# A change to a kernel

A Trainium2 kernel in Tile. Each change is traced through the code before it is run; then its result is given, and at the end why.

## The inputs

From the reference program:

~~~python
kernel_name = 'mk_adaln_attn_ffn_d2_seqx_r8_2f8465'
~~~

The reference program's inputs, by name, type and shape:

~~~text
x: float32 [16, 128, 128]
itok_B_0_7: int32 [16]
fside_Bx2_0: float32 [16, 2]
condB_angle: float32 [16]
condB_zX: float32 [16]
condB_zY: float32 [16]
condB_zR: float32 [16]
itok_B_0_2: int32 [16]
L0_cond_weight: float32 [8, 128, 128]
L0_cond_bias: float32 [8, 128]
L0_attn_W_key: float32 [16, 128, 64]
L0_attn_W_query: float32 [16, 128, 64]
L0_attn_W_values: float32 [16, 128, 64]
L0_attn_W_output: float32 [16, 64, 128]
L0_attn_Bias_key: float32 [16, 64]
L0_attn_Bias_query: float32 [16, 64]
L0_attn_Bias_values: float32 [16, 64]
L0_attn_Bias_output: float32 [128]
L0_ffn_Wqkv: float32 [6, 128, 3072]
L0_ffn_q_scale: float32 [6, 64]
L0_ffn_k_scale: float32 [6, 64]
L0_ffn_Wo: float32 [6, 1024, 128]
L0_ffn_ln_g: float32 [6, 128]
L0_ffn_ln_b: float32 [6, 128]
L0_ffn_W1: float32 [6, 128, 682]
L0_ffn_b1: float32 [6, 682]
L0_ffn_W2: float32 [6, 341, 128]
L0_ffn_b2: float32 [6, 128]
L1_attn_Wq: float32 [128, 128]
L1_attn_Wk: float32 [128, 128]
L1_attn_Wv: float32 [128, 256]
L1_attn_Wg: float32 [128, 256]
L1_attn_Wgk1: float32 [128, 16]
L1_attn_Wgk2: float32 [16, 128]
L1_attn_bgk2: float32 [128]
L1_attn_Wo: float32 [256, 128]
L1_attn_rms_w: float32 [64]
L1_cond2_expert_wi: float32 [4, 128, 512]
L1_cond2_expert_wo: float32 [4, 512, 128]
L1_cond2_share_wi: float32 [3, 128, 512]
L1_cond2_share_wo: float32 [3, 512, 128]
L1_cond2_gate_vecs: float32 [3, 4]
L1_cond2_gate_w1: float32 [512, 128]
L1_cond2_gate_w2: float32 [128, 4]
L1_ffn_Wg: float32 [128, 8]
L1_ffn_bg: float32 [8]
L1_ffn_W1: float32 [8, 128, 128]
L1_ffn_b1: float32 [8, 128]
L1_ffn_W2: float32 [8, 128, 128]
L1_ffn_b2: float32 [8, 128]
~~~

## The kernel

This version passes the check below. Parts that the changes do not touch are left out, as marked.

~~~python
# ... lines 1 to 4 stand in the diff
from concourse.masks import make_identity
from concourse._compat import with_exitstack
F32 = mybir.dt.float32
I32 = mybir.dt.int32
U32 = mybir.dt.uint32
AF = mybir.ActivationFunctionType
ALU = mybir.AluOpType
AX = mybir.AxisListType
P = 128
B = 16
EPS_MASK = 1e-10
class Ctx:
    def __init__(self, ctx, tc, a):
# ... lines 18 to 26 stand in the diff
        make_identity(nc, self.ident)
        self.ones = c.tile([1, P], F32, name="ones")
        nc.vector.memset(self.ones, 1.0)
        self.pidx = c.tile([P, 1], F32, name="pidx")
        nc.gpsimd.iota(
# ... lines 32 to 37 stand in the diff
def rsqrt(s, pool, dst, src, floor=None, mul=1.0, add=0.0):
    nc = s.nc
    shape = list(src.shape)
    v = pool.tile(shape, F32, name="rsq_v")
    nc.vector.tensor_scalar(v, src, mul, add, ALU.mult, ALU.add)
    if floor is not None:
        nc.vector.tensor_scalar(v, v, floor, None, ALU.max)
    bits = pool.tile(shape, I32, name="rsq_i")
    nc.vector.tensor_scalar(bits, v.bitcast(I32), 1, None, ALU.logical_shift_right)
    y = pool.tile(shape, I32, name="rsq_y")
    nc.vector.tensor_scalar(y, bits, -1.0, float(0x5F3759DF), ALU.mult, ALU.add)
    y = y.bitcast(F32)
    t = pool.tile(shape, F32, name="rsq_t")
    for k in range(3):
        nc.vector.scalar_tensor_tensor(t, y, -0.5, y, ALU.mult, ALU.mult)
        nc.vector.tensor_tensor(t, t, v, ALU.mult)
        o = dst if k == 2 else y
        nc.vector.scalar_tensor_tensor(o, t, 1.5, y, ALU.add, ALU.mult)
def stage_attn0(s, xres):
    tc, nc, a = s.tc, s.nc, s.a
    with ExitStack() as ctx:
        wp = ctx.enter_context(tc.tile_pool(name="a0_w", bufs=1))
        big = ctx.enter_context(tc.tile_pool(name="a0_big", bufs=2))
        p3 = ctx.enter_context(tc.tile_pool(name="a0_p3", bufs=3))
        sm = ctx.enter_context(tc.tile_pool(name="a0_sm", bufs=4))
        tok = wp.tile([P, B], I32, name="tok")
        nc.sync.dma_start(out=tok, in_=a["tok7"].partition_broadcast(P))
        tokf = wp.tile([P, B], F32, name="tokf")
        nc.vector.tensor_copy(tokf, tok)
        rows = wp.tile([P, B], U32, name="rows")
        nc.vector.tensor_scalar(rows, tokf, 128.0, s.pidx[:, 0:1], ALU.mult, ALU.add)
        onehot = wp.tile([8, B], F32, name="onehot")
        nc.vector.tensor_scalar(onehot, tokf[0:8], s.pidx[0:8, 0:1], None, ALU.is_equal)
        xT = wp.tile([P, B, P], F32, name="xT")
        nc.sync.dma_start(out=xT, in_=a["xT"])
# ... lines 73 to 75 left out
        for b in range(B):
            w = wp.tile([P, P], F32, name=f"wcond{b}")
            nc.gpsimd.indirect_dma_start(
                out=w, out_offset=None, in_=a["c0_wT"],
                in_offset=bass.IndirectOffsetOnAxis(ap=rows[:, b : b + 1], axis=0),
                bounds_check=8 * P - 1,
            )
            wcond.append(w)
# ... lines 84 to 89 left out
        wo = wp.tile([P, 8, P], F32, name="wo")
        nc.scalar.dma_start(out=wo, in_=a["a0_wo"].rearrange("(c p) e -> p c e", p=P))
# ... lines 92 to 99 left out
        late = wp.tile([P, 512], I32, name="late")
        nc.sync.dma_start(out=late, in_=a["k_late"])
        pb = s.ps()
        nc.tensor.matmul(pb[:, 0:B], cbias, onehot, start=True, stop=True)
        biasT = wp.tile([P, B], F32, name="biasT")
        nc.vector.tensor_copy(biasT, pb[:, 0:B])
# ... lines 106 to 119 left out
        for g in range(4):
# ... lines 121 to 123 left out
            for pr in range(8):
                pq = s.ps(1)
# ... lines 126 to 132 left out
            for i in range(4):
                b = 4 * g + i
                v = p3.tile([P, 1024], F32, name="v")
                for hf in range(2):
                    pv = s.ps(1)
                    cols = slice(hf * 512, hf * 512 + 512)
# ... lines 139 to 141 left out
                oT = p3.tile([P, 8, P], F32, name="oT")
                for half in range(2):
                    po = s.ps()
                    for r in (0, 64):
                        sc = s.ps()
                        for j in range(4):
                            pr = 4 * half + j
                            cols = slice(i * P, i * P + P)
# ... lines 150 to 157 left out
                        pT, _ = softmax4(s, p3, sm, sc)
                        for j in range(4):
                            hd = 8 * half + 2 * j + r // 64
# ... lines 161 to 170 left out
                pout = s.ps()
# ... lines 172 to 177 left out
def softmax4(s, p3, sm, sc, after=None):
    nc = s.nc
    sc3 = sc.rearrange("p (h k) -> p h k", h=4)
    nm = sm.tile([P, 4], F32, name="nm")
    nc.vector.tensor_reduce(nm, sc3, AX.X, ALU.max, negate=True)
    pe = p3.tile([P, 4, P], F32, name="pe")
    den = sm.tile([P, 4], F32, name="den")
    with ExitStack() as order:
        if after is not None:
            order.enter_context(s.tc.issue_after(after.ins))
        for h in range(4):
            last = nc.scalar.activation(
                pe[:, h, :], sc3[:, h, :], AF.Exp, bias=nm[:, h : h + 1],
                accum_out=den[:, h : h + 1],
            )
    rden = sm.tile([P, 4], F32, name="rden")
    nc.vector.reciprocal(rden, den)
    nc.vector.tensor_tensor(pe, pe, rden.unsqueeze(2).to_broadcast([P, 4, P]), ALU.mult)
    pt = s.ps()
    for h in range(4):
        nc.tensor.transpose(pt[:, h * P : (h + 1) * P], pe[:, h, :], s.ident)
    pT = p3.tile([P, 4, P], F32, name="pT")
    nc.scalar.copy(pT.rearrange("p h k -> p (h k)"), pt)
    return pT, last
# ... lines 202 to 204 left out
def stage_warp(s, xres, xw):
    tc, nc, a = s.tc, s.nc, s.a
    kap = 127.0 / 128.0
    with ExitStack() as ctx:
        wp = ctx.enter_context(tc.tile_pool(name="wa_w", bufs=1))
        p2 = ctx.enter_context(tc.tile_pool(name="wa_p2", bufs=2))
# ... lines 211 to 214 left out
        nc.sync.dma_start(out=dx, in_=a["fsideT"].partition_broadcast(P))
# ... lines 216 to 220 left out
        nc.vector.tensor_scalar(turns, turns, ROUND, None, ALU.add)
        nc.vector.tensor_scalar(turns, turns, ROUND, None, ALU.subtract)
        for part in TWO_PI_PARTS:
            nc.vector.scalar_tensor_tensor(th, turns, -part, th, ALU.mult, ALU.add)
# ... lines 225 to 227 left out
        nc.vector.tensor_scalar(quarter, quarter, 1.5707963267948966, None, ALU.add)
# ... lines 229 to 237 left out
        nc.vector.tensor_scalar(off, dx, kap, 63.5, ALU.mult, ALU.add)
# ... lines 239 to 246 left out
        row = table("row", [P, 4, P], [[32, 4], [0, P]], -64)
        rem = table("rem", [P, 32], [[1, 32]], 0)
        col = col.rearrange("p g j -> p (g j)")
        row = row.rearrange("p g j -> p (g j)")
        nidx = wp.tile([P, 1], F32, name="nidx")
        nc.vector.tensor_scalar(nidx, s.pidx, -1.0, None, ALU.mult)
        for b in range(B):
            at = slice(b, b + 1)
            base, step = [], []
            for k, (cj, ci) in enumerate(((kc, nks), (ks, kc))):
                t = p2.tile([P, 512], F32, name=f"base{k}")
                nc.vector.tensor_scalar(t, col, cj[:, at], off[:, k, at], ALU.mult, ALU.add)
                nc.vector.scalar_tensor_tensor(t, row, ci[:, at], t, ALU.mult, ALU.add)
                base.append(t)
                u = p2.tile([P, 32], F32, name=f"step{k}")
                nc.vector.tensor_scalar(u, rem, ci[:, at], nidx[:, 0:1], ALU.mult, ALU.add)
                step.append(u)
            acc = s.ps()
            for r in range(32):
                hats = []
                for k in range(2):
                    h = p4.tile([P, 512], F32, name=f"hat{k}")
                    shift = step[k][:, r : r + 1]
                    if k == 0:
                        nc.scalar.activation(h, base[k], AF.Abs, bias=shift)
                        nc.scalar.activation(h, h, AF.Relu, bias=1.0, scale=-1.0)
                    else:
                        nc.vector.tensor_scalar(h, base[k], shift, None, ALU.add)
                        nc.vector.scalar_tensor_tensor(h, h, -1.0, h, ALU.mult, ALU.min)
                        nc.scalar.activation(h, h, AF.Relu, bias=1.0)
                    hats.append(h)
                pt = s.ps(1)
                nc.tensor.matmul(pt, xres[:, b, :], hats[0], start=True, stop=True)
                prod = p4.tile([P, 512], F32, name="prod")
                nc.vector.tensor_tensor(prod, pt, hats[1], ALU.mult)
                for g in range(4):
                    nc.tensor.matmul(
                        acc[32 * g : 32 * g + 32, 0:P],
                        sel[:, 31 - r : 63 - r],
                        prod[:, g * P : (g + 1) * P],
                        start=(r == 0),
# ... lines 288 to 520 stand in the diff
    return t
def stage_gla(s, xres):
    tc, nc, a = s.tc, s.nc, s.a
    with ExitStack() as ctx:
        wp = ctx.enter_context(tc.tile_pool(name="gl_w", bufs=1))
        p2 = ctx.enter_context(tc.tile_pool(name="gl_p2", bufs=2))
        p4 = ctx.enter_context(tc.tile_pool(name="gl_p4", bufs=4))
        sm = ctx.enter_context(tc.tile_pool(name="gl_sm", bufs=4))
        z = load(s, wp, "z", [P, 3, B], a["zT"].partition_broadcast(P))
        lap = load(s, wp, "lap", [P, P], a["k_lap"])
        tri = load(s, wp, "tri", [P, P], a["k_cumsum"])
        after = load(s, wp, "after", [P, 512], a["k_after"])
        wqk = load(s, wp, "wqk", [P, 2 * P], a["gl_wqk"], nc.scalar)
        wvg = load(s, wp, "wvg", [P, 512], a["gl_wvg"], nc.scalar)
        wgk1 = load(s, wp, "wgk1", [P, 16], a["gl_wgk1"])
        wgk2 = load(s, wp, "wgk2", [16, P], a["gl_wgk2"])
        bgk2 = load(s, wp, "bgk2", [1, P], a["gl_bgk2"])
        wo = load(s, wp, "wo", [P, 2, P], a["gl_wo"].rearrange("(c p) e -> p c e", p=P))
        rms = load(s, wp, "rms", [P, 64], a["gl_rms"].partition_broadcast(P))
        zero = wp.tile([P, 512], F32, name="zero")
        nc.vector.memset(zero, 0.0)
# ... lines 542 to 544 left out
        for g in range(4):
            xg = xres[:, 4 * g : 4 * g + 4, :]
            lx = p2.tile([P, 4, P], F32, name="lx")
            nc.gpsimd.tensor_tensor(
                lx[:, :, 1 : P - 1], xg[:, :, 0 : P - 2], xg[:, :, 2:P], ALU.add
            )
            for to, frm in ((0, 1), (P - 1, P - 2)):
                nc.vector.tensor_scalar(
                    lx[:, :, to : to + 1], xg[:, :, frm : frm + 1], 2.0, None, ALU.mult
                )
            flat = lambda t: t.rearrange("p i f -> p (i f)")
            nc.vector.scalar_tensor_tensor(flat(lx), flat(xg), -2.0, flat(lx), ALU.mult, ALU.add)
            py = s.ps()
            nc.tensor.matmul(py, lap, flat(xg), start=True, stop=True)
            om = p2.tile([P, 4, P], F32, name="om")
            nc.gpsimd.tensor_scalar(om, xg, -1.0, 1.0, ALU.mult, ALU.add)
            c = p2.tile([P, 4, P], F32, name="c")
            pt = s.ps(1)
            for i in range(4):
                b = 4 * g + i
                cols = slice(i * P, (i + 1) * P)
                nc.scalar.activation(c[:, i, :], py[:, cols], AF.Copy, scale=z[:, 1, b : b + 1])
                nc.vector.scalar_tensor_tensor(
                    c[:, i, :], lx[:, i, :], z[:, 0, b : b + 1], c[:, i, :], ALU.mult, ALU.add
                )
                nc.vector.scalar_tensor_tensor(
                    om[:, i, :], xg[:, i, :], z[:, 2, b : b + 1], om[:, i, :], ALU.mult, ALU.mult
                )
                nc.gpsimd.tensor_tensor(c[:, i, :], c[:, i, :], om[:, i, :], ALU.add)
                nc.tensor.transpose(pt[:, cols], c[:, i, :], s.ident)
            nc.vector.tensor_copy(cT[:, g, :], pt)
            for i in range(4):
                b = 4 * g + i
                pv = s.ps()
                nc.tensor.matmul(
                    pv, cT[:, g, i * P : (i + 1) * P], wvg, start=True, stop=True
                )
                nc.vector.tensor_copy(v[:, b, :], pv[:, 0:256])
                silu = nc.scalar.activation(gate[:, b, :], pv[:, 256:512], AF.Silu)
                nc.gpsimd.tensor_tensor(
                    gate[:, b, :].rearrange("p (h d) -> p h d", h=4),
                    gate[:, b, :].rearrange("p (h d) -> p h d", h=4),
                    rms.unsqueeze(1).to_broadcast([P, 4, 64]), ALU.mult,
                )
        with tc.issue_after(silu.ins):
            nc.scalar.preload_act_table_set("natural_log_exp_and_others")
            for g in range(4):
                gla_group(s, g, xres, cT, v, gate, wqk, wgk1, wgk2, bgk2, wo, tri, after, zero,
                          p2, p4, sm)
def gla_group(s, g, xres, cT, v, gate, wqk, wgk1, wgk2, bgk2, wo, tri, after, zero, p2, p4, sm):
    nc = s.nc
    cg = cT[:, g, :]
    pu = s.ps(1)
# ... lines 598 to 601 left out
    for i in range(4):
        cols = slice(i * P, (i + 1) * P)
# ... lines 604 to 607 left out
    nc.scalar.activation(lg, lg, AF.Exp, scale=-1.0)
    nc.scalar.activation(lg, lg, AF.Ln, bias=1.0)
    nc.vector.scalar_tensor_tensor(lg, pz, 0.0, lg, ALU.min, ALU.subtract)
    pb = s.ps(1)
    for i in range(4):
        cols = slice(i * P, (i + 1) * P)
# ... lines 614 to 619 left out
    nc.scalar.activation(e2, pb, AF.Exp, scale=-1.0)
# ... lines 621 to 625 left out
    pq = s.ps(1)
# ... lines 627 to 638 left out
    for h in range(4):
        rows = slice(32 * h, 32 * h + 32)
        pa = s.ps()
        for i in range(4):
            t0, t1, t2 = i * P, i * P + 64, i * P + P
            at = dict(start=True, stop=True)
# ... lines 645 to 651 left out
    pout = s.ps(1)
    for pair in range(2):
        po = s.ps()
# ... lines 655 to 664 left out
        sq = p2.tile([P, 8, 64], F32, name="sq")
        nc.scalar.activation(sq.rearrange("p h d -> p (h d)"), po, AF.Square)
        ss = sm.tile([P, 8], F32, name="ss")
        nc.vector.tensor_reduce(ss, sq, AX.X, ALU.add)
        r = sm.tile([P, 8], F32, name="r")
        rsqrt(s, sm, r, ss, mul=1.0 / 64, add=1e-5)
        on = p2.tile([P, 8, 64], F32, name="on")
# ... lines 672 to 676 left out
        b0 = 4 * g + 2 * pair
# ... lines 678 to 680 left out
        pt = s.ps(1)
        for k in range(4):
            cols = slice(k * P, (k + 1) * P)
            nc.tensor.transpose(pt[:, cols], onf[:, cols], s.ident)
        oT = p2.tile([P, 512], F32, name="oT")
# ... lines 686 to 696 left out
    xg = xres[:, 4 * g : 4 * g + 4, :]
    nc.vector.tensor_tensor(xg, pout.rearrange("p (i f) -> p i f", i=4), xg, ALU.add)
def stage_experts(s, xres, zT):
    tc, nc, a = s.tc, s.nc, s.a
    with ExitStack() as ctx:
        wp = ctx.enter_context(tc.tile_pool(name="me_w", bufs=1))
        we = ctx.enter_context(tc.tile_pool(name="me_e", bufs=6))
        p2 = ctx.enter_context(tc.tile_pool(name="me_p2", bufs=2))
        p3 = ctx.enter_context(tc.tile_pool(name="me_p3", bufs=3))
        sm = ctx.enter_context(tc.tile_pool(name="me_sm", bufs=1))
# ... lines 707 to 709 left out
        rows = []
# ... lines 711 to 726 left out
        pv = softmax_rows(s, sm, gvs, "gv")
# ... lines 728 to 742 left out
        for g in range(4):
            pt = s.ps(1)
            for i in range(4):
                nc.tensor.transpose(pt[:, i * P : (i + 1) * P], xres[:, 4 * g + i, :], s.ident)
            xT = p2.tile([P, 4, P], F32, name="xT")
            nc.scalar.copy(xT.rearrange("p i t -> p (i t)"), pt)
            for e in range(3):
                hT = p2.tile([P, 4, 512], F32, name="hT")
# ... lines 751 to 760 left out
                po = s.ps()
                for i in range(4):
                    cols = slice(i * P, (i + 1) * P)
# ... lines 764 to 771 left out
            po = s.ps()
            for i in range(4):
                b = 4 * g + i
                cols = slice(i * P, (i + 1) * P)
# ... lines 776 to 801 left out
        pg = s.ps()
# ... lines 803 to 825 left out
        ones = sm.tile([B, P], F32, name="ones16")
        nc.vector.memset(ones, 1.0)
        pr = s.ps()
# ... lines 829 to 833 left out
        for g in range(4):
            pt = s.ps(1)
            for i in range(4):
# ... lines 837 to 839 left out
                for c in range(1, 4):
                    nc.vector.scalar_tensor_tensor(
                        t, comps[:, b, c, :], gall[:, b, c : c + 1], t, ALU.mult, ALU.add
                    )
                nc.tensor.transpose(pt[:, i * P : (i + 1) * P], t, s.ident)
            nc.scalar.copy(zT[:, g, :], pt)
def softmax_rows(s, pool, src, name):
    nc = s.nc
    n, m = src.shape
    nm = pool.tile([n, 1], F32, name=f"{name}_nm")
    nc.vector.tensor_reduce(nm, src, AX.X, ALU.max, negate=True)
    e = pool.tile([n, m], F32, name=f"{name}_e")
    den = pool.tile([n, 1], F32, name=f"{name}_den")
    nc.scalar.activation(e, src, AF.Exp, bias=nm, accum_out=den)
    nc.vector.reciprocal(den, den)
    nc.vector.tensor_scalar(e, e, den[:, 0:1], None, ALU.mult)
    return e
def stage_top1(s, xres, zT, out):
    tc, nc, a = s.tc, s.nc, s.a
    E = 8
    with ExitStack() as ctx:
        wp = ctx.enter_context(tc.tile_pool(name="t1_w", bufs=1))
        p3 = ctx.enter_context(tc.tile_pool(name="t1_p3", bufs=3))
        wg = load(s, wp, "wg", [P, E], a["t1_wg"])
        bg = load(s, wp, "bg", [1, E], a["t1_bg"])
        w1 = load(s, wp, "w1", [P, E, P], a["t1_w1"].rearrange("e h i -> h e i"), nc.scalar)
        w2 = load(s, wp, "w2", [P, E, P], a["t1_w2"].rearrange("e i h -> i e h"), nc.scalar)
        b1 = load(s, wp, "b1", [P, E], a["t1_b1T"])
        b2 = load(s, wp, "b2", [1, E, P], a["t1_b2"])
        pl = s.ps()
        for b in range(B):
            cols = slice(b * E, (b + 1) * E)
            nc.tensor.matmul(pl[:, cols], s.ones, bg, start=True, stop=False)
            nc.tensor.matmul(
                pl[:, cols], zT[:, b // 4, (b % 4) * P : (b % 4 + 1) * P], wg,
# ... lines 875 to 886 left out
        nc.vector.tensor_reduce(top, lg, AX.X, ALU.max)
        nc.vector.tensor_tensor(hot, lg, top.unsqueeze(2).to_broadcast(full), ALU.is_equal)
        nc.vector.tensor_tensor(hot, hot, left.unsqueeze(1).to_broadcast(full), ALU.mult)
        nc.vector.tensor_reduce(top, hot, AX.X, ALU.max)
        nc.vector.tensor_tensor(hot, hot, top.unsqueeze(2).to_broadcast(full), ALU.is_equal)
        for g in range(4):
            for e in range(E):
                ph = s.ps(1)
                nc.tensor.matmul(ph, w1[:, e, :], zT[:, g, :], start=True, stop=True)
                hT = p3.tile([P, 512], F32, name="hT")
                nc.scalar.activation(hT, ph, AF.Gelu, bias=b1[:, e : e + 1])
                po = s.ps()
                for i in range(4):
                    cols = slice(i * P, (i + 1) * P)
                    nc.tensor.matmul(po[:, cols], s.ones, b2[:, e, :], start=True, stop=False)
                    nc.tensor.matmul(po[:, cols], hT[:, cols], w2[:, e, :], start=False, stop=True)
                for i in range(4):
                    b = 4 * g + i
                    nc.vector.scalar_tensor_tensor(
                        xres[:, b, :], po[:, i * P : (i + 1) * P], hot[:, b, e : e + 1],
                        xres[:, b, :], ALU.mult, ALU.add,
                    )
            bs = slice(4 * g, 4 * g + 4)
            nc.sync.dma_start(out=out[bs].rearrange("b t f -> t b f"), in_=xres[:, bs, :])
@with_exitstack
def tile_rec_block(ctx: ExitStack, tc: tile.TileContext, a: dict, out: bass.AP):
    s = Ctx(ctx, tc, a)
    nc = tc.nc
    xres = s.const.tile([P, B, P], F32, name="xres")
# ... lines 916 to 927 stand in the diff
    half = np.arange(0, 64, 2, dtype=np.float64)
# ... lines 929 to 935 stand in the diff
        lap[1 if k == 0 else k - 1, k] += 1
        lap[P - 2 if k == P - 1 else k + 1, k] += 1
    pick = np.zeros((3, 2, 4), np.float32)
    for k in range(3):
        pick[k, 0, k] = pick[k, 1, k + 1] = 1
# ... lines 941 to 953 stand in the diff
    }
def layouts(np, i):
    sub = lambda pre: {k[len(pre):]: np.asarray(v) for k, v in i.items() if k.startswith(pre)}
    a0, lo, gl = sub("L0_attn_"), sub("L0_ffn_"), sub("L1_attn_")
    me, t1 = sub("L1_cond2_"), sub("L1_ffn_")
    x = np.asarray(i["x"])
    heads = lambda w: w.transpose(1, 0, 2).reshape(P, 1024)
    swap = lambda t: np.concatenate([t[:, 32:], t[:, :32]], 1)
    b1 = np.zeros((DEPTH, P, 6), np.float32)
    for c, (at, n) in enumerate(A_PARTS):
        b1[:, :n, c] = lo["b1"][:, at : at + n]
        b1[:, :n, 3 + c] = lo["b1"][:, 341 + at : 341 + at + n]
    wo = me["expert_wo"].reshape(4, 4, P, P).transpose(0, 2, 1, 3).reshape(4, P, 512)
    return {
        "x": x,
        "xT": x.transpose(2, 0, 1),
        "tok7": np.asarray(i["itok_B_0_7"]),
        "tok2": np.asarray(i["itok_B_0_2"]),
        "angle": np.asarray(i["condB_angle"]),
        "fsideT": np.asarray(i["fside_Bx2_0"]).T,
        "zT": np.stack([np.asarray(i[k]) for k in ("condB_zX", "condB_zY", "condB_zR")]),
        "c0_wT": np.asarray(i["L0_cond_weight"]).transpose(0, 2, 1).reshape(1024, P),
        "c0_bias": np.asarray(i["L0_cond_bias"]),
        "a0_wq": heads(a0["W_query"]),
        "a0_wk": heads(a0["W_key"]),
        "a0_wv": heads(a0["W_values"]),
        "a0_wo": a0["W_output"].reshape(1024, P),
        "a0_bqk": np.stack(
            [a0["Bias_query"].reshape(8, P).T, a0["Bias_key"].reshape(8, P).T], 1
        ),
        "a0_bv": a0["Bias_values"].reshape(1, 1024),
        "a0_bo": a0["Bias_output"].reshape(1, P),
        "lo_wqkv": lo["Wqkv"],
        "lo_wo": lo["Wo"],
# ... lines 988 to 997 stand in the diff
        "gl_wgk1": gl["Wgk1"],
        "gl_wgk2": gl["Wgk2"],
        "gl_bgk2": gl["bgk2"][None],
        "gl_wo": gl["Wo"],
        "gl_rms": gl["rms_w"],
        "me_table": np.concatenate([me["expert_wi"], wo], 2).reshape(512, 1024),
        "me_swi": me["share_wi"],
        "me_swo": me["share_wo"],
        "me_gv": me["gate_vecs"],
        "me_gw1": me["gate_w1"],
        "me_gw2": me["gate_w2"],
        "t1_wg": t1["Wg"],
        "t1_bg": t1["bg"][None],
        "t1_w1": t1["W1"],
        "t1_w2": t1["W2"],
        "t1_b1T": t1["b1"].T,
        "t1_b2": t1["b2"][None],
        **shape_constants(np),
    }
_OUTS = [((16, 128, 128), "float32")]
def kernel(**inputs):
    import numpy as _np
    import concourse.bacc as _bacc
    import concourse.tile as _tile
    from concourse import mybir as _mybir
    from concourse.bass_utils import run_bass_kernel_spmd as _run
    nc = _bacc.Bacc("TRN2", target_bir_lowering=False, num_devices=1)
    arrays, args, outs = {}, {}, []
    for name, a in layouts(_np, inputs).items():
        a = _np.ascontiguousarray(a)
        arrays[f"in_{name}_dram"] = a
        args[name] = nc.dram_tensor(
            f"in_{name}_dram", a.shape, _mybir.dt.from_np(a.dtype), kind="ExternalInput"
        ).ap()
    for i, (shape, dtype) in enumerate(_OUTS):
        dt = _mybir.dt.from_np(_np.dtype(dtype))
        outs.append(nc.dram_tensor(f"out_{i}_dram", shape, dt, kind="ExternalOutput").ap())
# ... lines 1035 to 1038 left out
~~~

## The check

Each version is built for the chip and then run in the instruction-level simulator with its race detector on. The run must end, and the outputs must be finite and agree with the reference within bounds. A version can fail by a data race, a semaphore race, a deadlock, NaN or inf, wrong values, a read of memory that it has not written, or a refusal by the build. The simulator fills memory that was never written with NaN and refuses most reads of bytes that still belong to an earlier tile. Tile gives a tile its slot at its first write; tiles of one tag take their slots in the order in which the code first writes them, while other ready work may be reordered; a deadlock over slots is found when the kernel is built.

## Change 1, to the kernel above

~~~diff
--- before.py
+++ after.py
@@ -1,4 +1,4 @@
-from contextlib import ExitStack
+from contextlib import ExitStack, contextmanager
 import concourse.bass as bass
 import concourse.tile as tile
 from concourse import mybir
@@ -18,9 +18,7 @@
         self.tc, self.nc, self.a = tc, tc.nc, a
         nc = self.nc
         self.const = ctx.enter_context(tc.tile_pool(name="const", bufs=1))
-        self.psum = ctx.enter_context(
-            tc.tile_pool(name="psum", bufs=4, space=bass.MemoryType.PSUM)
-        )
+        self.psum = None
         self.n = 0
         c = self.const
         self.ident = c.tile([P, P], F32, name="ident")
@@ -32,6 +30,12 @@
             self.pidx, pattern=[[0, 1]], base=0, channel_multiplier=1,
             allow_small_or_imprecise_dtypes=True,
         )
+    @contextmanager
+    def banks(self):
+        with self.tc.tile_pool(name="psum", bufs=4, space=bass.MemoryType.PSUM) as pool:
+            self.psum = pool
+            yield
+        self.psum = None
     def ps(self, side=0):
         self.n += 1
         return self.psum.tile([P, 512], F32, tag=f"ps{side}", name=f"ps{self.n}")
@@ -288,233 +292,268 @@
                         stop=(r == 31),
                     )
             nc.scalar.copy(xw[:, b, :], acc[:, 0:P])
-NEG = -1e30
+NEG = -1e25
 DEPTH = 6
+BF16 = mybir.dt.bfloat16
 A_PARTS = ((0, 128), (128, 128), (256, 85))
-def shifted_T(s, pt, dst, scale=None, bias=None, first=None):
+LO, HI = slice(0, 64), slice(64, P)
+class Local:
+    def __init__(self, s, ctx):
+        self.s, self.tc, self.nc, self.a = s, s.tc, s.nc, s.a
+        nc, pool = self.nc, lambda name, n: ctx.enter_context(s.tc.tile_pool(name=name, bufs=n))
+        self.c, self.w = pool("lo_c", 1), pool("lo_w", 2)
+        self.p2, self.p3, self.sm = pool("lo_p2", 2), pool("lo_p3", 3), pool("lo_sm", 4)
+        self.psum = ctx.enter_context(
+            s.tc.tile_pool(name="lo_ps", bufs=2, space=bass.MemoryType.PSUM)
+        )
+        self.n = 0
+        c = self.c
+        self.rot = load(s, c, "rot", [P, 4, 64], self.a["k_rot"])
+        band = load(s, c, "band", [P, P], self.a["k_band"])
+        self.band = c.tile([P, P], BF16, name="band16")
+        nc.vector.tensor_copy(self.band, band)
+        self.ident16 = c.tile([P, P], BF16, name="ident16")
+        nc.vector.tensor_copy(self.ident16, s.ident)
+        self.mean = c.tile([P, P], F32, name="mean")
+        nc.vector.memset(self.mean, 1.0 / P)
+        self.xs = c.tile([P, B, P + 4], F32, name="xs")
+        nc.vector.memset(self.xs[HI, :, 0:1], 0.0)
+    def ps(self, side):
+        self.n += 1
+        return self.psum.tile([P, 1024], F32, tag=f"lo{side}", name=f"lo{self.n}")
+    def halves(self, b0, n):
+        at = slice(b0, b0 + n)
+        return ((LO, self.xs[LO, at, 0:P]), (HI, self.xs[HI, at, 1 : P + 1]))
+def stage_local(s, xw, xres):
     nc = s.nc
-    p3 = pt.rearrange("p (i t) -> p i t", i=4)
-    lo, hi = slice(0, 64), slice(64, P)
-    if scale is None:
-        nc.scalar.copy(dst[lo], p3[lo])
-        nc.vector.tensor_copy(dst[hi, :, 1:P], p3[hi, :, 0 : P - 1])
-        nc.gpsimd.memset(dst[hi, :, 0:1], 0.0)
-        return
-    for rows, to, frm in (
-        (lo, dst[lo], p3[lo]),
-        (hi, dst[hi, :, 1:P], p3[hi, :, 0 : P - 1]),
-        (hi, dst[hi, :, 0:1], first),
-    ):
-        nc.vector.tensor_scalar(to, frm, scale[rows], bias[rows], ALU.mult, ALU.add)
-def stage_local(s, xw, xres):
-    tc, nc, a = s.tc, s.nc, s.a
     with ExitStack() as ctx:
-        cp = ctx.enter_context(tc.tile_pool(name="lo_c", bufs=1))
-        wp = ctx.enter_context(tc.tile_pool(name="lo_w", bufs=2))
-        p2 = ctx.enter_context(tc.tile_pool(name="lo_p2", bufs=2))
-        p3 = ctx.enter_context(tc.tile_pool(name="lo_p3", bufs=3))
-        sm = ctx.enter_context(tc.tile_pool(name="lo_sm", bufs=4))
-        rot = cp.tile([P, 4, 64], F32, name="rot")
-        nc.sync.dma_start(out=rot, in_=a["k_rot"])
-        outside = cp.tile([P, 512], I32, name="outside")
-        nc.sync.dma_start(out=outside, in_=a["k_band"])
-        neg = cp.tile([P, 512], F32, name="neg")
-        nc.vector.memset(neg, NEG)
-        down = cp.tile([P, P], F32, name="down")
-        nc.sync.dma_start(out=down, in_=a["k_down"])
-        up = cp.tile([P, P], F32, name="up")
-        nc.sync.dma_start(out=up, in_=a["k_up"])
-        last_exp = last_gelu = None
-        for L in range(DEPTH):
-            wqkv = wp.tile([P, 3072], F32, name="wqkv")
-            nc.sync.dma_start(out=wqkv, in_=a["lo_wqkv"][L])
-            wo = wp.tile([P, 8, P], F32, name="wo")
-            nc.sync.dma_start(out=wo, in_=a["lo_wo"][L].rearrange("(c p) e -> p c e", p=P))
-            w1 = wp.tile([P, 682], F32, name="w1")
-            nc.sync.dma_start(out=w1, in_=a["lo_w1"][L])
-            w2 = wp.tile([P, 3, P], F32, name="w2")
-            for c, (lo, n) in enumerate(A_PARTS):
-                nc.sync.dma_start(out=w2[0:n, c, :], in_=a["lo_w2"][L, lo : lo + n])
-            b1 = wp.tile([P, 6], F32, name="b1")
-            nc.sync.dma_start(out=b1, in_=a["lo_b1"][L])
-            b2 = wp.tile([1, P], F32, name="b2")
-            nc.sync.dma_start(out=b2, in_=a["lo_b2"][L : L + 1])
-            gb = wp.tile([P, 2], F32, name="gb")
-            nc.sync.dma_start(out=gb, in_=a["lo_gb"][L])
-            scl = wp.tile([P, 4, 64], F32, name="scl")
-            nc.sync.dma_start(out=scl, in_=a["lo_scale"][L].partition_broadcast(P))
-            tab = wp.tile([P, 4, 64], F32, name="tab")
-            nc.gpsimd.tensor_tensor(tab, rot, scl, ALU.mult)
-            for g in range(4):
-                pt = s.ps(1)
-                for i in range(4):
+        lo = Local(s, ctx)
+        for b0 in range(0, B, 8):
+            pt = lo.ps(0)
+            for i in range(8):
+                nc.tensor.transpose(pt[:, i * P : (i + 1) * P], xw[:, b0 + i, :], s.ident)
+            for rows, x in lo.halves(b0, 8):
+                nc.scalar.copy(x, pt[rows].rearrange("p (i t) -> p i t", i=8))
+        units = [(L, b) for L in range(DEPTH) for b in range(B)]
+        w, waiting, exp, gelu = None, None, None, None
+        for L, b in units:
+            if b == 0:
+                w = layer_weights(lo, L)
+            exp = local_attention(lo, w, b, gelu)
+            if waiting is not None:
+                gelu = feed_forward(lo, *waiting, exp)
+                waiting = None
+            if b % 4 == 3:
+                waiting = (w, b - 3)
+        feed_forward(lo, *waiting, exp)
+        for b0 in range(0, B, 4):
+            pt = lo.ps(0)
+            for i in range(4):
+                for rows, x in lo.halves(b0 + i, 1):
                     nc.tensor.transpose(
-                        pt[:, i * P : (i + 1) * P], xw[:, 4 * g + i, :], s.ident
+                        pt[:, i * P + rows.start : i * P + rows.stop],
+                        x.rearrange("p i t -> p (i t)"), s.ident[rows, rows],
                     )
-                xsT = p2.tile([P, 4, P], F32, name="xsT")
-                shifted_T(s, pt, xsT)
-                for i in range(4):
-                    last_exp = local_attention(
-                        s, p2, p3, sm, xsT[:, i, :], wqkv, wo, tab, outside, neg,
-                        xw[:, 4 * g + i, :], last_gelu,
-                    )
-            st = p2.tile([P, B, 2, 6], F32, name="st")
-            for b in range(B):
-                for h in range(2):
-                    nc.vector.bn_stats(st[:, b, h, :], xw[:, b, 64 * h : 64 * h + 64])
-            pd = s.ps()
+            xg = xres[:, b0 : b0 + 4, :]
+            nc.vector.tensor_tensor(
+                xg, pt[:, 0:512].rearrange("p (i f) -> p i f", i=4), xg, ALU.add
+            )
+def layer_weights(lo, L):
+    s, nc, a, wp = lo.s, lo.nc, lo.a, lo.w
+    w = {
+        "qkv": load(s, wp, "wqkv", [P, 3072], a["lo_wqkv"][L]),
+        "o": load(s, wp, "wo", [P, 8, P], a["lo_wo"][L].rearrange("(c p) e -> p c e", p=P)),
+        "2": wp.tile([P, 3, P], F32, name="w2"),
+    }
+    w1 = load(s, wp, "w1", [P, 682], a["lo_w1"][L])
+    for c, (at, n) in enumerate(A_PARTS):
+        nc.sync.dma_start(out=w["2"][0:n, c, :], in_=a["lo_w2"][L, at : at + n])
+    b1 = load(s, wp, "b1", [P, 6], a["lo_b1"][L])
+    gbb = load(s, wp, "gbb", [P, 3], a["lo_gbb"][L])
+    scl = load(s, wp, "scl", [P, 4, 64], a["lo_scale"][L].partition_broadcast(P))
+    w["tab"] = wp.tile([P, 4, 64], F32, name="tab")
+    nc.gpsimd.tensor_tensor(w["tab"], lo.rot, scl, ALU.mult)
+    w["b2"] = gbb[:, 2:3]
+    pb = lo.ps(1)
+    nc.vector.memset(pb[:, 0:6], 0.0)
+    for k in range(2):
+        for c, (at, n) in enumerate(A_PARTS):
             nc.tensor.matmul(
-                pd[:, 0 : B * 6].rearrange("p (b k) -> p b k", b=B),
-                down, st[:, :, 1, :], start=True, stop=True,
-            )
-            nc.vector.tensor_copy(
-                st[:, :, 1, :], pd[:, 0 : B * 6].rearrange("p (b k) -> p b k", b=B)
-            )
-            nc.vector.memset(st[0:1, :, 1, 0:1], 32.0)
-            nc.vector.memset(st[0:1, :, 1, 3:4], 32.0)
-            mv = p2.tile([P, B, 2], F32, name="mv")
-            for b in range(B):
-                nc.vector.bn_aggr(mv[:, b, :], st[:, b].rearrange("p h k -> p (h k)"))
-            rn = p2.tile([P, 2, B], F32, name="rn")
-            rsqrt(s, sm, rn[:, 0, :], mv[:, :, 1], add=1e-5)
-            nc.vector.scalar_tensor_tensor(
-                rn[:, 1, :], mv[:, :, 0], -1.0, rn[:, 0, :], ALU.mult, ALU.mult
-            )
-            pu = s.ps()
-            rnf = rn.rearrange("p k b -> p (k b)")
-            nc.tensor.matmul(pu[:, 0:32], up, rnf, start=True, stop=True)
-            ru = p2.tile([P, 2, B], F32, name="ru")
-            nc.vector.tensor_copy(ru.rearrange("p k b -> p (k b)"), pu[:, 0:32])
-            pf = s.ps()
-            nc.tensor.matmul(pf[:, 0:B], s.ones, rn[0:1, 1, :], start=True, stop=True)
-            first = p2.tile([P, B, 1], F32, name="first")
-            nc.vector.tensor_copy(first[:, :, 0], pf[:, 0:B])
-            for g in range(4):
-                pt = s.ps(1)
-                for i in range(4):
-                    b = 4 * g + i
-                    xh = p3.tile([P, P], F32, name="xh")
-                    for h, k in ((0, rn), (1, ru)):
-                        cols = slice(64 * h, 64 * h + 64)
-                        nc.gpsimd.tensor_scalar(
-                            xh[:, cols], xw[:, b, cols], k[:, 0, b : b + 1],
-                            k[:, 1, b : b + 1], ALU.mult, ALU.add,
-                        )
-                    nc.tensor.transpose(pt[:, i * P : (i + 1) * P], xh, s.ident)
-                xnT = p2.tile([P, 4, P], F32, name="xnT")
-                shifted_T(
-                    s, pt, xnT, gb[:, 0:1], gb[:, 1:2], first[64:P, 4 * g : 4 * g + 4, :]
-                )
-                xnf = xnT.rearrange("p i t -> p (i t)")
-                hT = p2.tile([P, 3, 512], F32, name="hT")
-                for c, (lo, n) in enumerate(A_PARTS):
-                    pg = s.ps(1)
-                    nc.tensor.matmul(
-                        pg[0:n], w1[:, 341 + lo : 341 + lo + n], xnf, start=True, stop=True
-                    )
-                    ge = p3.tile([P, 512], F32, name="ge")
-                    with tc.issue_after(last_exp.ins):
-                        last_gelu = nc.scalar.activation(
-                            ge[0:n], pg[0:n], AF.Gelu, bias=b1[0:n, 3 + c : 4 + c]
-                        )
-                    pa = s.ps()
-                    nc.tensor.matmul(
-                        pa[0:n], w1[:, lo : lo + n], xnf, start=True, stop=True
-                    )
-                    nc.vector.scalar_tensor_tensor(
-                        hT[0:n, c, :], pa[0:n], b1[0:n, c : c + 1], ge[0:n], ALU.add, ALU.mult
-                    )
-                po = s.ps()
-                for i in range(4):
-                    cols = slice(i * P, (i + 1) * P)
-                    nc.tensor.matmul(po[:, cols], s.ones, b2, start=True, stop=False)
-                    for c, (lo, n) in enumerate(A_PARTS):
-                        nc.tensor.matmul(
-                            po[:, cols], hT[0:n, c, cols], w2[0:n, c, :],
-                            start=False, stop=(c == 2),
-                        )
-                xg = xw[:, 4 * g : 4 * g + 4, :]
-                nc.vector.tensor_tensor(
-                    xg, po.rearrange("p (i f) -> p i f", i=4), xg, ALU.add
-                )
-        for g in range(4):
-            bs = slice(4 * g, 4 * g + 4)
-            nc.gpsimd.tensor_tensor(xres[:, bs, :], xres[:, bs, :], xw[:, bs, :], ALU.add)
-def local_attention(s, p2, p3, sm, xsT, wqkv, wo, tab, outside, neg, xb, after):
-    nc = s.nc
+                pb[0:n, 3 * k + c : 3 * k + c + 1], w1[:, 341 * k + at : 341 * k + at + n],
+                gbb[:, 1:2], start=True, stop=True,
+            )
+    w["b1"] = wp.tile([P, 6], F32, name="b1n")
+    nc.vector.tensor_tensor(w["b1"], pb[:, 0:6], b1, ALU.add)
+    w["1"] = wp.tile([P, 682], F32, name="w1n")
+    nc.gpsimd.tensor_scalar(w["1"], w1, gbb[:, 0:1], None, ALU.mult)
+    return w
+def local_attention(lo, w, b, after):
+    s, nc, p2, p3, sm = lo.s, lo.nc, lo.p2, lo.p3, lo.sm
+    xT = lo.xs[:, b, 0:P]
+    heads = lambda t: t.rearrange("p (h d) -> p h d", d=64)
     ss = sm.tile([P, 32], F32, name="ss")
-    banks = []
-    for c in range(4):
-        pq = s.ps(1)
-        nc.tensor.matmul(pq, xsT, wqkv[:, c * 512 : c * 512 + 512], start=True, stop=True)
-        sq = p3.tile([P, 8, 64], F32, name="sq")
-        nc.scalar.activation(sq.rearrange("p h d -> p (h d)"), pq, AF.Square)
-        nc.vector.tensor_reduce(ss[:, 8 * c : 8 * c + 8], sq, AX.X, ALU.add)
-        banks.append(pq)
+    rotated = []
+    for k in range(2):
+        pq = lo.ps(0)
+        for c in range(2):
+            nc.tensor.matmul(
+                pq[:, c * 512 : c * 512 + 512], xT,
+                w["qkv"][:, k * 1024 + c * 512 : k * 1024 + c * 512 + 512],
+                start=True, stop=True,
+            )
+        sq = p2.tile([P, 1024], F32, name="sq")
+        nc.scalar.activation(sq, pq, AF.Square)
+        nc.vector.tensor_reduce(ss[:, 16 * k : 16 * k + 16], heads(sq), AX.X, ALU.add)
+        t = p3.tile([P, 16, 64], F32, name="t")
+        u = p2.tile([P, 16, 64], F32, name="u")
+        for j, to in enumerate((t, u)):
+            nc.vector.tensor_tensor(
+                to, heads(pq),
+                w["tab"][:, 2 * k + j, :].unsqueeze(1).to_broadcast([P, 16, 64]), ALU.mult,
+            )
+        for h in range(2):
+            at, other = slice(32 * h, 32 * h + 32), slice(32 - 32 * h, 64 - 32 * h)
+            nc.gpsimd.tensor_tensor(t[:, :, at], t[:, :, at], u[:, :, other], ALU.add)
+        rotated.append(t)
+    pv = lo.ps(0)
+    for c in range(2):
+        nc.tensor.matmul(
+            pv[:, c * 512 : c * 512 + 512], xT, w["qkv"][:, 2048 + c * 512 : 2560 + c * 512],
+            start=True, stop=True,
+        )
+    v = p3.tile([P, 1024], F32, name="v")
+    nc.scalar.copy(v, pv)
     r = sm.tile([P, 32], F32, name="r")
     rsqrt(s, sm, r, ss, floor=1e-24)
-    qkT = p2.tile([P, 16, P], F32, name="qkT")
-    for c in range(4):
-        cs, sn = tab[:, 2 * (c // 2), :], tab[:, 2 * (c // 2) + 1, :]
-        qh = p3.tile([P, 8, 64], F32, name="qh")
+    t = rotated[1]
+    nc.gpsimd.tensor_tensor(
+        t, t, r[:, 16:32].unsqueeze(2).to_broadcast([P, 16, 64]), ALU.mult
+    )
+    qkT = []
+    for k in range(2):
+        pt = lo.ps(0)
+        flat = rotated[k].rearrange("p h d -> p (h d)")
+        for j in range(8):
+            cols = slice(j * P, (j + 1) * P)
+            nc.tensor.transpose(pt[:, cols], flat[:, cols], s.ident)
+        t = p2.tile([P, 8, P], F32, name=f"qkT{k}")
+        nc.scalar.copy(t.rearrange("p c t -> p (c t)"), pt)
+        qkT.append(t)
+    pes, pTs = [], []
+    for half in range(2):
+        sc = lo.ps(1)
+        for k in range(2):
+            nc.tensor.matmul(
+                sc[:, k * 512 : k * 512 + 512].rearrange("p (h k) -> p h k", h=4), lo.ident16,
+                lo.band.unsqueeze(1).to_broadcast([P, 4, P]), start=True, stop=False,
+                skip_group_check=True,
+            )
+        for j in range(4):
+            pr = 4 * half + j
+            for k, rows in enumerate((LO, HI)):
+                nc.tensor.matmul(
+                    sc[:, k * 512 + j * P : k * 512 + j * P + P],
+                    qkT[0][rows, pr, :], qkT[1][rows, pr, :], start=False, stop=True,
+                    skip_group_check=True,
+                )
+        sc3 = sc.rearrange("p (h k) -> p h k", h=8)
+        nm = sm.tile([P, 8], F32, name="nm")
+        nc.vector.tensor_reduce(nm, sc3, AX.X, ALU.max, negate=True)
+        rq = r[:, 8 * half : 8 * half + 8].rearrange("p (j k) -> p k j", k=2)
         nc.vector.tensor_tensor(
-            qh, banks[c].rearrange("p (h d) -> p h d", h=8),
-            r[:, 8 * c : 8 * c + 8].unsqueeze(2).to_broadcast([P, 8, 64]), ALU.mult,
-        )
-        t1 = p3.tile([P, 8, 64], F32, name="t1")
-        nc.vector.tensor_tensor(t1, qh, cs.unsqueeze(1).to_broadcast([P, 8, 64]), ALU.mult)
-        t2 = p3.tile([P, 8, 64], F32, name="t2")
-        for h in range(2):
-            to, frm = slice(32 * h, 32 * h + 32), slice(32 - 32 * h, 64 - 32 * h)
-            nc.gpsimd.tensor_tensor(
-                t2[:, :, to], qh[:, :, frm],
-                sn[:, to].unsqueeze(1).to_broadcast([P, 8, 32]), ALU.mult,
-            )
-        nc.gpsimd.tensor_tensor(t2, t2, t1, ALU.add)
-        t2f = t2.rearrange("p h d -> p (h d)")
-        pt = s.ps(1)
-        for j in range(4):
-            cols = slice(j * P, (j + 1) * P)
-            nc.tensor.transpose(pt[:, cols], t2f[:, cols], s.ident)
-        nc.scalar.copy(qkT[:, 4 * c : 4 * c + 4, :].rearrange("p c t -> p (c t)"), pt)
-    v = p3.tile([P, 1024], F32, name="v")
-    for h in range(2):
-        pv = s.ps(1)
+            nm.rearrange("p (k j) -> p k j", k=2), nm.rearrange("p (k j) -> p k j", k=2), rq,
+            ALU.mult,
+        )
+        pe = p3.tile([P, 8, P], F32, name="pe")
+        den = sm.tile([P, 8], F32, name="den")
+        with ExitStack() as order:
+            if after is not None:
+                order.enter_context(lo.tc.issue_after(after.ins))
+            for h in range(8):
+                hd = 8 * half + 2 * (h % 4) + h // 4
+                last = nc.scalar.activation(
+                    pe[:, h, :], sc3[:, h, :], AF.Exp, bias=nm[:, h : h + 1],
+                    scale=r[:, hd : hd + 1], accum_out=den[:, h : h + 1],
+                )
+        nc.vector.reciprocal(den, den)
+        nc.gpsimd.tensor_tensor(pe, pe, den.unsqueeze(2).to_broadcast([P, 8, P]), ALU.mult)
+        pes.append(pe)
+    for pe in pes:
+        pt = lo.ps(1)
+        for h in range(8):
+            nc.tensor.transpose(pt[:, h * P : (h + 1) * P], pe[:, h, :], s.ident)
+        pT = p3.tile([P, 8, P], F32, name="pT")
+        nc.vector.tensor_copy(pT.rearrange("p h k -> p (h k)"), pt)
+        pTs.append(pT)
+    po = lo.ps(1)
+    for pr in range(8):
+        for k, rows in enumerate((LO, HI)):
+            hd = 2 * pr + k
+            nc.tensor.matmul(
+                po[rows, pr * P : (pr + 1) * P], v[:, hd * 64 : hd * 64 + 64],
+                pTs[pr // 4][:, 4 * k + pr % 4, :], start=True, stop=True,
+            )
+    oT = p2.tile([P, 8, P], F32, name="oT")
+    nc.scalar.copy(oT.rearrange("p c t -> p (c t)"), po)
+    pout = lo.ps(1)
+    for c in range(8):
         nc.tensor.matmul(
-            pv, xsT, wqkv[:, 2048 + h * 512 : 2560 + h * 512], start=True, stop=True
-        )
-        nc.scalar.copy(v[:, h * 512 : h * 512 + 512], pv)
-    oT = p3.tile([P, 8, P], F32, name="oT")
-    for half in range(2):
-        po = s.ps()
-        for r0 in (0, 64):
-            sc = s.ps()
-            for j in range(4):
-                pr = 4 * half + j
-                nc.tensor.matmul(
-                    sc[:, j * P : (j + 1) * P],
-                    qkT[r0 : r0 + 64, pr, :],
-                    qkT[r0 : r0 + 64, 8 + pr, :],
-                    start=True,
-                    stop=True,
-                )
-            nc.vector.copy_predicated(sc, outside, neg)
-            pT, last = softmax4(s, p3, sm, sc, after)
-            for j in range(4):
-                hd = 8 * half + 2 * j + r0 // 64
-                nc.tensor.matmul(
-                    po[r0 : r0 + 64, j * P : (j + 1) * P],
-                    v[:, hd * 64 : hd * 64 + 64],
-                    pT[:, j, :],
-                    start=True,
-                    stop=True,
-                )
-        nc.scalar.copy(oT[:, 4 * half : 4 * half + 4, :].rearrange("p c t -> p (c t)"), po)
-    pout = s.ps()
-    for c in range(8):
-        nc.tensor.matmul(pout[:, 0:P], oT[:, c, :], wo[:, c, :], start=(c == 0), stop=(c == 7))
-    nc.vector.tensor_tensor(xb, pout[:, 0:P], xb, ALU.add)
+            pout[:, 0:P], w["o"][:, c, :], oT[:, c, :], start=(c == 0), stop=(c == 7)
+        )
+    for rows, x in lo.halves(b, 1):
+        x = x.rearrange("p i t -> p (i t)")
+        nc.vector.tensor_tensor(x, pout[rows, 0:P], x, ALU.add)
     return last
+def feed_forward(lo, w, b0, exp):
+    s, nc, p2, p3, sm = lo.s, lo.nc, lo.p2, lo.p3, lo.sm
+    x = lo.xs[:, b0 : b0 + 4, 0:P]
+    four = lambda t: t.rearrange("p (i t) -> p i t", i=4)
+    pm = lo.ps(0)
+    nc.tensor.matmul(four(pm[:, 0:512]), lo.mean, x, start=True, stop=True)
+    xc = p2.tile([P, 512], F32, name="xc")
+    nc.vector.scalar_tensor_tensor(four(xc), four(pm[:, 0:512]), -1.0, x, ALU.mult, ALU.add)
+    sq = p2.tile([P, 512], F32, name="sqc")
+    nc.scalar.activation(sq, xc, AF.Square)
+    for i in range(4):
+        nc.tensor.matmul(
+            pm[:, 512 + i : 513 + i], sq[:, i * P : (i + 1) * P], lo.mean[:, 0:1],
+            start=True, stop=True,
+        )
+    rstd = sm.tile([P, 4], F32, name="rstd")
+    rsqrt(s, sm, rstd, pm[:, 512:516], add=1e-5)
+    pr = lo.ps(1)
+    for i in range(4):
+        nc.tensor.matmul(
+            pr[:, i * P : (i + 1) * P], rstd[:, i : i + 1].to_broadcast([P, P]), s.ident,
+            start=True, stop=True,
+        )
+    nc.vector.tensor_tensor(xc, pr[:, 0:512], xc, ALU.mult)
+    hT = p2.tile([P, 3, 512], F32, name="hT")
+    for c, (at, n) in enumerate(A_PARTS):
+        pg = lo.ps(0)
+        for k in range(2):
+            nc.tensor.matmul(
+                pg[0:n, 512 * k : 512 * k + 512], w["1"][:, 341 * k + at : 341 * k + at + n], xc,
+                start=True, stop=True,
+            )
+        ge = p2.tile([P, 512], F32, name="ge")
+        with lo.tc.issue_after(exp.ins):
+            gelu = nc.scalar.activation(
+                ge[0:n], pg[0:n, 512:1024], AF.Gelu, bias=w["b1"][0:n, 3 + c : 4 + c]
+            )
+        nc.vector.scalar_tensor_tensor(
+            hT[0:n, c, :], pg[0:n, 0:512], w["b1"][0:n, c : c + 1], ge[0:n], ALU.add, ALU.mult
+        )
+    po = lo.ps(1)
+    for c, (at, n) in enumerate(A_PARTS):
+        nc.tensor.matmul(
+            po[:, 0:512], w["2"][0:n, c, :], hT[0:n, c, :], start=(c == 0), stop=(c == 2)
+        )
+    for rows, x in lo.halves(b0, 4):
+        nc.vector.scalar_tensor_tensor(
+            x, four(po[rows, 0:512]), w["b2"][rows], x, ALU.add, ALU.add
+        )
+    return gelu
 def load(s, pool, name, shape, src, eng=None):
     t = pool.tile(list(shape), src.dtype, name=name)
     (eng or s.nc.sync).dma_start(out=t, in_=src)
@@ -916,12 +955,14 @@
     nc.sync.dma_start(out=xres, in_=a["x"].rearrange("b t f -> t b f"))
     xw = s.const.tile([P, B, P], F32, name="xw")
     zT = s.const.tile([P, 4, 512], F32, name="zT")
-    stage_attn0(s, xres)
-    stage_warp(s, xres, xw)
+    with s.banks():
+        stage_attn0(s, xres)
+        stage_warp(s, xres, xw)
     stage_local(s, xw, xres)
-    stage_gla(s, xres)
-    stage_experts(s, xres, zT)
-    stage_top1(s, xres, zT, out)
+    with s.banks():
+        stage_gla(s, xres)
+        stage_experts(s, xres, zT)
+        stage_top1(s, xres, zT, out)
 def shape_constants(np):
     t = np.arange(P)
     row, col = t[:, None], t[None, :]
@@ -929,7 +970,7 @@
     freq = row / 10000.0 ** (half / 64)
     scale = ((half + 25.6) / 89.6) ** ((row - 64) / 16.0)
     freq, scale = np.concatenate([freq, freq], 1), np.concatenate([scale, scale], 1)
-    cos, sin = np.cos(freq), np.sin(freq) * np.where(np.arange(64) < 32, -1.0, 1.0)
+    cos, sin = np.cos(freq), np.sin(freq) * np.where(np.arange(64) < 32, 1.0, -1.0)
     lap = np.zeros((P, P), np.float32)
     for k in range(P):
         lap[k, k] -= 2
@@ -941,13 +982,11 @@
     late, band, after = col > row, (col > row) | (col < row - 32), row > col
     return {
         "k_late": np.tile(late.astype(np.int32), (1, 4)),
-        "k_band": np.tile(band.astype(np.int32), (1, 4)),
+        "k_band": np.where(band, NEG, 0).astype(np.float32),
         "k_after": np.tile(after.astype(np.int32), (1, 4)),
         "k_rot": np.stack(
             [8 * cos * scale, 8 * sin * scale, cos / scale, sin / scale], 1
         ).astype(np.float32),
-        "k_down": np.eye(P, k=1, dtype=np.float32),
-        "k_up": np.eye(P, k=-1, dtype=np.float32),
         "k_lap": lap,
         "k_cumsum": ((row // 64 == col // 64) & (row <= col)).astype(np.float32) / 16,
         "k_pick": pick,
@@ -988,10 +1027,9 @@
         "lo_w1": lo["W1"],
         "lo_w2": lo["W2"],
         "lo_b1": b1,
-        "lo_b2": lo["b2"],
-        "lo_gb": np.stack([lo["ln_g"], lo["ln_b"]], -1),
+        "lo_gbb": np.stack([lo["ln_g"], lo["ln_b"], lo["b2"]], -1),
         "lo_scale": np.stack(
-            [lo["q_scale"], swap(lo["q_scale"]), lo["k_scale"], swap(lo["k_scale"])], 1
+            [lo["q_scale"], lo["q_scale"], lo["k_scale"], lo["k_scale"]], 1
         ),
         "gl_wqk": np.concatenate([gl["Wq"], gl["Wk"]], 1),
         "gl_wvg": np.concatenate([gl["Wv"], gl["Wg"]], 1),
~~~

### Trace

1. The diff, hunk by hunk.
- `Ctx` loses its permanent PSUM pool. `banks()` opens it per group of stages: tags `ps0`, `ps1`, 4 bufs each.
- `NEG` becomes -1e25.
- `Local` adds the PSUM pool `lo_ps` (tags `lo0`, `lo1`, 2 bufs, `[P,1024]` fp32), bf16 `band16` and `ident16`, `mean`, and `xs [P,B,132]`.
- `stage_local` keeps the residual transposed in `xs`, defers each `feed_forward` by one unit, and transposes back at the end.
- `layer_weights` folds gain and bias into `w1n` and `b1n`.
- `local_attention` and `feed_forward` are rewritten.
- Host side: the sign of `sin`, a float `k_band`, `lo_gbb`, an unswapped `lo_scale`.

2. PSUM space. `lo_ps` takes 2 tags × 2 bufs × 4 KiB = 16 KiB, all 8 banks. The first `banks()` block closes before `stage_local` and the second opens after it, so the total fits exactly.

3. SBUF space, KiB per partition.
- const: about 19.
- `lo_c`: rot 1, band 0.5, two bf16 tiles 0.5, mean 0.5, xs 8.25, sum 10.75.
- `lo_w`: 12 + 4 + 1.5 + 2×2.7 + 2 + small, about 25, ×2 = 50.
- `lo_p2`: sq 4, u 4, qkT 8, oT 4, xc 2, sqc 2, hT 6, ge 2 = 32, ×2 = 64.
- `lo_p3`: t, v, pe, pT at 4 each, ×3 = 48.
The sum is near 195 against about 208, which leaves room.

4. Layout of `xs`. HI data of token t is stored in column t+1, LO data in column t. `xs[:, b, 0:P]` therefore reads LO token t beside HI token t-1, which is the old shift. Is every byte read written first? LO columns 0..127 and HI columns 1..128 come from `nc.scalar.copy(x, pt[rows]...)`. HI column 0 comes from `memset(self.xs[HI, :, 0:1], 0.0)`. LO column 128 and columns 129..131 are never read. Updates go through `halves`, so column 0 stays zero through all six layers.

5. Slot cycles. In attention, `lo0` is written as pq0, pq1, pv, pt0, pt1. pv needs the slot of pq0, whose readers (Square and two multiplies into `t`, `u`) need nothing later. pt0 takes the slot of pq1 on the same terms. `lo1` is written as sc0, sc1, pt, pt, po, pout. The first pt waits for the Exps of sc0, and pout waits for the copy of the second pt. `t` holds 2 of 3 slots, `pe` 2 of 3, `pT` 2 of 3.
At unit (1,0), `layer_weights(1)` takes the second weight slot while `feed_forward(w0, 12)` still reads the first. At (2,0) the first slot is free, since that call was traced right after unit (1,0). The `issue_after` edges point only at earlier-traced instructions: gelu before the next Exps, exp before the gelus. No cycle forms.

6. Order of values under deferral. `feed_forward` for batches 0..3 is traced after attention of b=4, which touches only batch 4. For batches 12..15 it is traced after (L+1, 0), before (L+1, 12). The last group is flushed by `feed_forward(lo, *waiting, exp)`. Each batch still sees attention, then feed-forward.

7. Rotary. Old output at `to`: q[to]·cos·scale[to] + q[frm]·sin_old[to]·scale[frm]. New: `t[at] += u[other]`, with u[other] = q[other]·sin_new[other]·scale[other]. sin_new[other] equals sin_old[at] after the sign flip, because the halves of `freq` and `scale` are duplicated. The key norm is applied by `r[:, 16:32]`. The query norm enters as the Exp scale.

8. Softmax indices. Position h = 4k + j holds head 8·half + 2j + k. `hd = 8*half + 2*(h%4) + h//4` agrees, `rq` viewed as `p k j` agrees, and `pTs[pr//4][:, 4*k + pr%4]` agrees with `hd = 2*pr + k`. r is positive, so the maximum commutes with the scale. -1e25·r stays finite even at r = 1e12, and the diagonal is never masked.

9. Accumulation in `sc`. One `start=True` matmul covers each whole bank (k=0 is bank 0, k=1 is bank 1) and sets its bits. The score matmuls then add with `start=False`. The Trainium skill, "PSUM — Partial Sum Buffer", states that a matmul without the first flag adds where the bit is set, so band plus score results. LO row tiles write bank 0 and HI row tiles bank 1, so the LO and HI row tiles never share a bank here. Both operands of the band matmul are bf16 with fp32 output.

10. `pb` in `layer_weights`. The memset writes columns 0..5 on all partitions. Six single matmuls overwrite `pb[0:n, col]`. Rows 85..127 of columns 2 and 5 keep the zero, so `pb[:, 0:6]` is fully written. The fold holds: W1ᵀ(g·x̂ + β) + b1, with columns 3k + c matching `b1`.

11. `feed_forward`. `pm` bank 0 holds the mean per token, bank 1 columns 512..515 the variance, each from a single matmul. The `pr` matmuls give out[m,n] = rstd[n], a row broadcast. Each VectorE instruction has one PSUM tensor input at most. `po` accumulates three parts with one `start=True`. In the last update, `w["b2"][rows]` and `x` start in the same quadrant. `po` in attention is written by column tiles at partitions 0 and 64 with full-row operands, as single groups.

12. The final transposes. For b0=0, i=0: the LO transpose reads `xs[0:64]` with `ident[0:64,0:64]` and writes `pt[:, 0:64]`. The next instruction reads `xs[64:128]` with `ident[64:128,64:128]` and writes `pt[:, 64:128]`. The Trainium skill, "TensorE: Matmul & The Clock Gate", says the row tile follows the start partition of the operands and that matmuls in distinct row groups run concurrently. These two are row tiles 0 and 64. Both write partitions 0..127, and all eight transposes of a trip land in columns 0..511, one 2 KiB bank. Does anything order them? They are adjacent on TensorE, write disjoint columns of one tile, and share no data dependency. Tile gives two TensorE instructions queue order only, which does not suffice across row tiles. By the PSUM page cited in step 9, different row tiles writing one bank × quadrant collide unless software synchronises them. No line does. The pattern repeats for i=1..3 and b0=4, 8, 12. The old code and step 9 keep the LO and HI row tiles in separate banks; this loop does not.

13. Weighing. Space, slots, initialisation and arithmetic close in steps 2 to 11. A builder refusal of a new operand form, such as the zero-step `rstd` weights or the broadcast `band`, is not shown by any printed line. The fault the printed lines do show is step 12: two row tiles writing one PSUM bank with no wait, on every trip of the last loop. The forecast is a PSUM bank conflict at the first LO/HI pair of those transposes.

Verdict before the run: it fails with a data race (chance of passing: 27 in 100).

### Result

The version failed with a data race.

~~~text
PsumBankConflict: PSUM bank conflict (core 0): PE WRITE(lo1209_28950) and the earlier PE WRITE(lo1209_28950) both use PSUM bank 2, partitions 0-31, and nothing orders them: the earlier instruction is PE instruction #12358 and engine PE is only synchronized with PE instructions through #12354. PSUM collision: two Tensor Engine matmuls from different row tiles (stationary operands at SBUF partitions 0 and 64, tiling mode 64x128) write the same PSUM bank quadrant (partitions 0-127 and 0-127) without ordering. The PE array runs different row tiles of one tiling mode concurrently; on trn2 this is NRT error 1004 (PSUM_COLLISION) at 4 or more fp32 columns per matmul and silently wrong sums at 1-2 columns.
Prior Instruction I-28951 :  PE Matmult out=[dt.float32@lo1209_28950_set:[[1024, 128], [1, 64]]] in=[dt.float32@ident_58_set:[[128, 64], [1, 64]], dt.float32@xs_10554_set:[[2112, 64], [1, 128]]] start_tensor_calc=True stop_tensor_calc=True is_transpose=True tile_size=(64, 128) tile_position=(0, 0) 
Current Instruction I-28952 :  PE Matmult out=[dt.float32@lo1209_28950_set+64:[[1024, 128], [1, 64]]] in=[dt.float32@ident_58_set+8256:[[128, 64], [1, 64]], dt.float32@xs_10554_set+135169:[[2112, 64], [1, 128]]] start_tensor_calc=True stop_tensor_calc=True is_transpose=True tile_size=(64, 128) tile_position=(64, 0) 
~~~

## Trying a fix

Step 12 found this fault: `lo1209` is the first `pt` of the last loop, and I-28951 at tile position (0, 0) and I-28952 at (64, 0) are its first LO and HI transposes, both in bank 2. Each row tile needs its own bank.

~~~diff
--- before.py
+++ after.py
@@ -350,13 +350,16 @@
             pt = lo.ps(0)
             for i in range(4):
-                for rows, x in lo.halves(b0 + i, 1):
+                for k, (rows, x) in enumerate(lo.halves(b0 + i, 1)):
                     nc.tensor.transpose(
-                        pt[:, i * P + rows.start : i * P + rows.stop],
+                        pt[:, 512 * k + 64 * i : 512 * k + 64 * i + 64],
                         x.rearrange("p i t -> p (i t)"), s.ident[rows, rows],
                     )
             xg = xres[:, b0 : b0 + 4, :]
-            nc.vector.tensor_tensor(
-                xg, pt[:, 0:512].rearrange("p (i f) -> p i f", i=4), xg, ALU.add
-            )
+            for k, rows in enumerate((LO, HI)):
+                nc.vector.tensor_tensor(
+                    xg[:, :, rows],
+                    pt[:, 512 * k : 512 * k + 256].rearrange("p (i f) -> p i f", i=4),
+                    xg[:, :, rows], ALU.add,
+                )
 def layer_weights(lo, L):
     s, nc, a, wp = lo.s, lo.nc, lo.a, lo.w
~~~

LO transposes fill columns 0 to 255 of the first bank and HI transposes columns 512 to 767 of the second, so no bank holds two row tiles. The two adds read exactly those columns and update features 0 to 63 and 64 to 127. The tile stays at 1024 columns, so PSUM space is unchanged. The remaining risk is a value error, or a fault in the later stages, that the conflict hid; the arithmetic in steps 4 to 11 makes it small. Chance of passing: 86 in 100.

The patched version passed the check.

The run confirms that giving the LO and HI transposes separate banks clears the conflict, and that no value error or later fault was hidden behind it; the patched version was not run on a chip. This is a cure: no wait is added, and the change keeps its transposed residual. It gives up one add per trip for two and half of each bank's columns. No other printed place needs mending.

## Why change 1 failed

The Trainium skill, "PSUM — Partial Sum Buffer", gives the rule: different row tiles may not access one bank at the same time, and software must order them, because queue order does not. Disjoint columns do not help. The fault is real on a chip: each of these transposes writes 64 fp32 columns, and for row-tile matmuls of 4 or more the same page gives error 1004 as measured.

Before the change the residual stayed token-major and was added into `xres` by `nc.gpsimd.tensor_tensor`, with no half-height transposes; the score matmuls of each `r0` had their own `sc`.

The trace in hindsight. The verdict before the run was right, and step 12 decided it. One count in step 3 is false: "const: about 19". `xres`, `xw` and `zT` are 8 KiB each and `ident` and `ones` 0.5 each, so it is about 25. With that and the `lo_sm` tiles, which step 3 leaves out, the total is a little above 200 rather than "near 195"; that is still below 208, and the build accepted it. Step 13's doubt about the zero-step `rstd` weights and the broadcast `band` is settled for the builder, since the patched version keeps both. The trace named no second fault, and the run showed none.

To carry over. When matmuls or transposes take operands from different start partitions (0 and 64), work out the PSUM bank and quadrants each writes. Disjoint columns do not help: where two row tiles of one tiling mode would write the same bank and quadrant, give each its own bank or put a wait or an explicit drain between them.
